# A change to a kernel

A Trainium2 kernel in raw Bass. Each change is traced through the code before it is run; then its result is given, and at the end why.

## The inputs

From the reference program:

~~~python
kernel_name = 'mk_vit_tower_d2_tok_img1024_r4_bfb637'
~~~

The reference program's inputs, by name, type and shape:

~~~text
x: float32 [16, 96, 96, 3]
L0_tok_W_proj: float32 [256, 768]
L0_tok_b_proj: float32 [256]
L0_tok_pos_emb: float32 [36, 256]
L0_attn_W_kqv: float32 [768, 256]
L0_ffn_Wp1: float32 [256, 128]
L0_ffn_bp1: float32 [128]
L0_ffn_Wp2: float32 [128, 8]
L0_ffn_bp2: float32 [8]
L0_ffn_W1: float32 [8, 256, 512]
L0_ffn_b1: float32 [8, 512]
L0_ffn_W2: float32 [8, 512, 256]
L0_ffn_b2: float32 [8, 256]
L0_ffn_Wo: float32 [256, 256]
L0_ffn_bo: float32 [256]
L1_attn_qkv_w: float32 [256, 768]
L1_attn_qkv_b: float32 [768]
L1_attn_out_w: float32 [256, 256]
L1_attn_out_b: float32 [256]
L1_attn_w1: float32 [256, 1024]
L1_attn_b1: float32 [1024]
L1_attn_w2: float32 [1024, 256]
L1_attn_b2: float32 [256]
L1_attn_g1: float32 [256]
L1_attn_be1: float32 [256]
L1_attn_g2: float32 [256]
L1_attn_be2: float32 [256]
L1_ffn_gate_w: float32 [8, 256]
L1_ffn_experts_gate_up: float32 [8, 704, 256]
L1_ffn_experts_down: float32 [8, 256, 352]
L1_ffn_shared_gate_w: float32 [704, 256]
L1_ffn_shared_up_w: float32 [704, 256]
L1_ffn_shared_down_w: float32 [256, 704]
L1_ffn_shared_expert_gate_w: float32 [1, 256]
~~~

## The kernel

This version passes the check below. Parts that the changes do not touch are left out, as marked.

~~~python
from contextlib import ExitStack
import numpy as np
import concourse.bass as bass
from concourse import mybir
F32 = mybir.dt.float32
F32R = mybir.dt.float32r
BF16 = mybir.dt.bfloat16
U32 = mybir.dt.uint32
ALU = mybir.AluOpType
ACT = mybir.ActivationFunctionType
AX = mybir.AxisListType
IMGS, SEQ, EMB, PATCH = 16, 36, 256, 768
TOK = IMGS * SEQ
CH = EMB // 128
HALVES = 2
# ... lines 16 to 21 stand in the diff
PAD = SLOT - SEQ
KP = PATCH // 128
EXP, FFN = 8, 512
PARTS = 3
# ... lines 26 to 40 left out
RT = 96
RC = HT // RT
# ... lines 43 to 47 left out
TILE = 128
TILES = (TOP * TOK + EXP * (TILE - 1)) // TILE
PER_EXPERT = -(-TOK // TILE)
XROWS = (EXP * PER_EXPERT + TILES - EXP) * TILE
# ... lines 52 to 69 left out
NORM_MM = counts_of(*((what, k) for k in (0, 1, 2, 4, 5) for what in ("mean", "variance")))
NORM_ACT = counts_of(("square", 0), ("root", 0), ("square", 1), ("root", 1), ("square", 2), ("root", TWICE),
                     ("root", 2), ("square", 4), ("root", 4), ("square", 5), ("root", 5))
NORM_DVE = counts_of(("centre", 0), ("scale", 0), ("centre", 1), ("scale", 1), ("centre", 2), ("scale", TWICE),
                     ("scale", 2), ("centre", 4), ("scale", 4), ("centre", 5), ("scale", 5))
NORM_BANK = ((0, 4), (7, 6), (6, 7), (6, 7), (6, 7), (4, 7))
# ... lines 76 to 87 left out
CONST = {}
# ... lines 89 to 91 left out
    CONST[_name] = (_at, _at + _n)
    _at += _n
NCONST = _at
CONST2 = {}
_at = 0
for _name, _n in (("before", RT), ("all", RT), ("least", PER_EXPERT), ("tiles", TILES), ("upto", EXP),
                  ("token", TOP * GROUPS), ("tile", TILES), ("limit", 1), ("spare", XROWS // TILE), ("step", 1)):
# ... lines 99 to 111 left out
def tower(nc, patches, w_proj, w_kqv, cols, consts, consts2, wp1, wp2, w1x, b1x, w2x, b2x, wo,
          qkv_w, kv_b, out_w, ffn_w1, ffn_w2, route_w, moe_gu, moe_down, out):
    with ExitStack() as ctx:
        def sb(name, shape, dt=F32, where=ctx):
            return where.enter_context(nc.sbuf_tensor(name, shape, dt))
# ... lines 117 to 134 left out
        cst = sb("cst", [128, NCONST])
# ... lines 136 to 145 left out
        rsums = sb("rsums", [128, 2, CH, 2 * SEQ])
# ... lines 147 to 155 left out
        pick = sb("pick", [8, HALVES, 8], U32)
# ... lines 157 to 159 left out
        bias_parts = sb("bias_parts", [PARTS * EXP, FFN + EMB], BF16)
        bias_raw = xs[0:PARTS * EXP].rearrange("p c n -> p (c n)")[:, 0:FFN + EMB]
        bias_off = rT[0:PARTS * EXP].rearrange("p c n -> p (c n)")[:, 0:FFN + EMB]
# ... lines 163 to 200 left out
        with ExitStack() as reg:
            w1s = sb("w1s", [128, 2, CH, FFN], where=reg)
# ... lines 203 to 210 left out
        with ExitStack() as reg:
            w1a = sb("w1a", [128, EXP, CH, FFN], where=reg)
# ... lines 213 to 239 left out
        tok_rows = [at("rows0", [RT, TOP, RC, ROW], 211264), at("rows1", [RT, TOP, RC, ROW], 65536)]
        yrow = at("yrow", [128, 2, EMB], 62336)
        acc = at("acc", [RT, GROUPS, EMB], 217440)
# ... lines 243 to 246 left out
        pad = at("pad", [128, EMB], 223584)
        pad_id = at("pad_id", [128, XROWS // TILE], 224640, U32)
        cst2 = at("cst2", [128, NCONST2], 227424)
        tri = at("tri", [RT, 2 * RT], 228640, BF16)
        chosen = at("chosen", [RT, GROUPS, TOP, EMB], 147520)
# ... lines 252 to 265 left out
        lgt = small("lgt", [RT, HALVES, RC, ROUTE])
        rmx = small("rmx", [RT, HALVES, RC, 8])
        rix = small("rix", [RT, HALVES, RC, 8], U32)
        rixf = small("rixf", [RT, HALVES, RC, TOP])
        rtok = small("rtok", [RT, HALVES, RC, ROUTE + 1])
        rex = small("rex", [RT, HALVES, RC, ROUTE + 1])
        rsum = small("rsum", [RT, HALVES, RC])
        mask = small("mask", [RT, HALVES, TOP, RC, EXP])
        msum = small("msum", [RT, HALVES, RC, EXP], BF16)
        sel = small("sel", [RT, HALVES, TOP, RC, EXP])
        rank_of = small("rank_of", [RT, HALVES, TOP, RC])
        place = small("place", [RT, HALVES, TOP, RC], U32)
        swt = small("swt", [RT, GROUPS])
        wts = small("wts", [RT, TOP, GROUPS])
# ... lines 280 to 288 left out
        def const2(name):
            return cst2[:, CONST2[name][0]:CONST2[name][1]]
        S = {}
        for name in (
            "alibi_in", "const_in", "kqv_in", "linear_in",
            "predictor_in", "bias_in", "route_in", "w1a_in", "w2a_in", "fw_in",
            "pool_setup", "bias_step", "bias_ready", "dve_step", "act_step",
            "patch_hi", "patch_lo", "tok_mm", "h_ready", "kq_hi", "kq_lo", "xn_hi", "xn_lo",
            "qk_mm", "q_ready", "kx_dve", "kx_act", "v_mm", "v_act", "v_dve",
# ... lines 298 to 304 stand in the diff
            "y_mm", "y_ready", "y_t", "yT_ready", "out_mm", "x_ready",
            "fw_hi", "fw_lo", "x_hi", "x_lo", "up_mm", "up_gelu", "hid_hi", "hid_lo", "ff_mm", "ff_added",
            "tri_ready", "pad_ready", "prefilled", "ids_ready",
            "route_mm", "routed", "r_exp", "x_turned", "row_act",
# ... lines 309 to 322 left out
        def half(t):
            return slice(t * HT, (t + 1) * HT)
        def img(i):
            return slice(i * SEQ, (i + 1) * SEQ)
        def slot(i):
            return slice(i * SEQ, i * SEQ + SLOT)
        def value_sums(o):
            return ps[:, 6, 0:2 * CH * 2 * SEQ].rearrange("p (o c n) -> p o c n", o=2, c=CH)[:, o]
        def padding(x):
            return x.rearrange("p c (i s) -> p c i s", s=SLOT)[:, :, :, SEQ:]
        def value_block(t, b, o):
            rows, i0 = slice(64 * o, 64 * o + 64), 8 * t + 4 * b
# ... lines 335 to 351 left out
        def group(g):
            return slice(RT * g, RT * g + RT)
        def turned(b):
            return ps[0:RT, b:b + 2, :].rearrange("p b n -> p (b n)")[:, 0:RC * EMB]
        def shared_out(e, g):
            return ps[0:RT, SHARED_BANK[e][g], 0:EMB]
        block = ctx.enter_context(nc.Block())
        @block.sync
        def _(sp):
            for k in range(KP):
                sp.dma_start(wp[:, k, :], w_proj[:, k, :]).then_inc(patch_in[k], 16)
                sp.dma_start(X[:, k, :], patches[:, k, :]).then_inc(patch_in[k], 16)
            small = CONST["alibi"][0]
            sp.dma_start(vec[:, :], cols).then_inc(S["const_in"], 16)
            sp.dma_start(cst[:, 0:small], consts[:, 0:small]).then_inc(S["const_in"], 16)
            sp.dma_start(cst2[:, :], consts2).then_inc(S["const_in"], 16)
            sp.dma_start(kqv[:, :, :], w_kqv).then_inc(S["kqv_in"], 16)
            sp.dma_start(cst[:, small:], consts[:, small:]).then_inc(S["alibi_in"], 16)
# ... lines 370 to 376 stand in the diff
            sp.dma_start(fw1[:, :, :], ffn_w1).then_inc(S["fw_in"], 16)
            sp.dma_start(fw2[:, :, :], ffn_w2).then_inc(S["fw_in"], 16)
            sp.wait_ge(S["pad_ready"], 1)
            sp.dma_start(xd.rearrange("(b p) f -> p b f", p=TILE)[:, :, 0:EMB],
                         pad[:, :].unsqueeze(1).to_broadcast([TILE, XROWS // TILE, EMB])).then_inc(S["prefilled"], 16)
            sp.wait_ge(S["f1_mm"], PAIRS)
            sp.wait_ge(S["f2_mm"], PAIRS)
            for j in range(3):
                load_weights(sp, j)
            sp.wait_ge(S["y_mm"], PAIRS)
            load_weights(sp, 3)
            sp.wait_ge(S["ff_mm"], HALVES * DC)
            for j in range(4, 7):
                load_weights(sp, j)
            def load_rows(t):
                if t >= ROWS_AHEAD:
                    sp.wait_ge(S["x_t"], t - ROWS_AHEAD + 1)
                if t >= ROW_SLOTS:
                    sp.wait_ge(y_out[(t - ROW_SLOTS) % Y_SEMS], 16 * ((t - ROW_SLOTS) // Y_SEMS + 1))
                b = sp.value_load(table[1:2, t:t + 1], min_val=0, max_val=XROWS // TILE - 1)
                sp.dma_start(xrow[t % ROW_SLOTS][:, :], xd[bass.ds(b * TILE, TILE), :])\
                  .then_inc(row_in[t % ROWS_AHEAD], 16)
            for t in range(HALVES):
                sp.wait_ge(x_out[t], 16 * TOP * RC)
            sp.wait_ge(S["routed"], DONE["table", 1])
            for t in range(TILES):
                load_rows(t)
            for b in range(Y_SEMS):
                sp.wait_ge(y_out[b], 16 * (TILES // Y_SEMS))
            for c in range(RC):
                rows = slice(2 * RT * c, 2 * RT * c + 2 * RT)
                sp.dma_start(chosen[:, 2 * c:2 * c + 2, :, :].rearrange("p g k f -> p g (k f)"),
                             yd[TOP * rows.start:TOP * rows.stop, :].rearrange("(g p k) f -> p g (k f)", p=RT, k=TOP))\
                  .then_inc(y_in[c], 16)
            for c in range(RC):
                sp.wait_ge(S["mixed"], c + 1)
                sp.dma_start(out[2 * RT * c:2 * RT * c + 2 * RT, :].rearrange("(g p) f -> p g f", p=RT),
                             acc[:, 2 * c:2 * c + 2, :]).then_inc(S["stored"], 16)
            sp.wait_ge(S["stored"], 16 * RC)
        @block.gpsimd
        def _(pool):
            pool.dma_start(wp1_sb[:, :, :], wp1).then_inc(S["predictor_in"], 16)
            pool.dma_start(wp2_sb[:, :], wp2).then_inc(S["predictor_in"], 16)
            for part in range(PARTS):
                rows = slice(EXP * part, EXP * part + EXP)
                pool.dma_start(bias_raw[rows, 0:FFN], b1x).then_inc(S["bias_in"], 16)
                pool.dma_start(bias_raw[rows, FFN:], b2x).then_inc(S["bias_in"], 16)
            pool.dma_start(route_sb[:, :, :], route_w).then_inc(S["route_in"], 16)
            pool.memset(eps_twice[:, :], EPS * EPS)
            pool.memset(eps[:, :], EPS).then_inc(S["pool_setup"], 1)
            pool.memset(xn[:, :, TOK:], 0.0).then_inc(S["pool_setup"], 1)
            pool.memset(q[:, :, TOK:], 0.0).then_inc(S["pool_setup"], 1)
# ... lines 429 to 469 stand in the diff
            pool.tensor_tensor(kv_lo, qkv[:, :, EMB:], kv_hi[:, :, :].bitcast(F32), ALU.subtract)\
                .then_inc(S["kv_lo"], 1)
            pool.wait_ge(S["pv_mm"], PAIRS)
            pool.wait_ge(S["fw_in"], 32)
            n = 0
            for raw, upper, lower in ((fw1, fw1_hi, fw1_lo), (fw2, fw2_hi, fw2_lo)):
                for k in range(CH):
                    width = raw.shape[1] // CH
                    part = slice(k * width, (k + 1) * width)
# ... lines 479 to 483 left out
            def split_weights(j):
                done = sum(PIECES) * j
                for part in range(2):
# ... lines 487 to 489 left out
                    for i in range(PIECES[part]):
                        piece = slice(width * i, width * i + width)
# ... lines 492 to 495 left out
            pool.wait_ge(S["f1_mm"], PAIRS)
            pool.wait_ge(S["f2_mm"], PAIRS)
            pool.memset(vx[:, :, :, 128:], 1.0).then_inc(S["pool_setup"], 1)
            pool.memset(padding(xp_hi).bitcast(F32), 0.0).then_inc(S["pool_setup"], 1)
            pool.memset(padding(xp_lo).bitcast(F32), 0.0).then_inc(S["pool_setup"], 1)
            pool.wait_ge(S["x_lo"], HALVES)
            tokens = const2("token")[0:RT, :].rearrange("p (k t c) -> p k t c", k=TOP, t=HALVES)
# ... lines 503 to 506 left out
            def dispatch(t, n):
# ... lines 508 to 514 left out
                pool.indirect_dma_start(xd, bass.IndirectOffsetOnAxis(place[:, t, k, c:c + 1], 0), tok_rows[t][:, k, c, :],
# ... lines 516 to 522 left out
            for t in range(TILES):
                pool.wait_ge(S["t_y"], t + 1)
                pool.indirect_dma_start(yd, bass.IndirectOffsetOnAxis(xrow[t % ROW_SLOTS][:, EMB:EMB + 1].bitcast(U32), 0),
                                        yrow[:, t % 2, :], None).then_inc(y_out[t % Y_SEMS], 16)
        @block.scalar
        def _(act):
            steps = [0]
            def link(ins):
                steps[0] += 1
                ins.then_inc(S["act_step"], 1)
                act.wait_ge(S["act_step"], steps[0])
            def square(k, t):
                act.wait_ge(norm_dve[t], NORM_DVE["centre", k])
                act.activation(sq[:, :, half(t)], xc[:, :, half(t)], ACT.Square).then_inc(norm_act[t], 1)
            def inverse_root(k, t):
                act.wait_ge(norm_mm[t], NORM_MM["variance", k])
                link(act.activation(rstd[:, half(t)], ps[:, NORM_BANK[k][t], 0:HT], ACT.Ln, bias=eps[:, :]))
                act.activation(rstd[:, half(t)], rstd[:, half(t)], ACT.Exp, scale=-0.5).then_inc(norm_act[t], 1)
            def inverse_root_twice(t):
                act.wait_ge(norm_mm[t], NORM_MM["variance", 2])
                link(act.activation(sq[:, 0, half(t)], ps[:, NORM_BANK[2][t], 0:HT], ACT.Ln, bias=eps_twice[:, :],
# ... lines 544 to 546 left out
            for k in range(1, KP):
                act.wait_ge(patch_in[k], 32)
                act.activation(X_hi[:, k, :], X[:, k, :], ACT.Copy)
                act.activation(wp_hi[:, k, :], wp[:, k, :], ACT.Copy).then_inc(S["patch_hi"], 1)
            act.wait_ge(S["kqv_in"], 16)
            act.activation(kq_hi[:, :, :], kqv[:, :, 0:2 * EMB], ACT.Copy).then_inc(S["kq_hi"], 1)
            act.wait_ge(S["pool_setup"], 3)
            for t in range(HALVES):
                square(0, t)
            for t in range(HALVES):
                inverse_root(0, t)
            for t in range(HALVES):
                act.wait_ge(norm_dve[t], 2)
                act.activation(xn_hi[:, :, half(t)], xn[:, :, half(t)], ACT.Copy).then_inc(S["xn_hi"], 1)
            act.wait_ge(S["const_in"], 48)
            for t in range(HALVES):
                act.wait_ge(S["qk_mm"], 2 * t + 1)
                act.activation(q[:, :, half(t)], ps[:, 4 * t + 2:4 * t + 4, 0:HT], ACT.Copy,
                               scale=float(EMB) ** -0.5).then_inc(S["q_ready"], 1)
                act.wait_ge(S["qk_mm"], 2 * t + 2)
                for g in range(CHH):
# ... lines 568 to 580 stand in the diff
                    act.wait_ge(S["pv_mm"], p - 1)
                src = ps[:, 4:6, :].rearrange("p b (j i s) -> p (b j) i s", j=4, i=2)
                for i in range(2):
                    last = act.activation(pT[:, p % 2, :, i, :], src[:, :, i, 0:SEQ], ACT.Copy)
                last.then_inc(S["pT_ready"], 1)
            def invert_sums(p):
                act.wait_ge(S["pv_mm"], p + 1)
                if p >= 2:
# ... lines 589 to 598 stand in the diff
                    if p >= 2:
# ... lines 600 to 608 stand in the diff
                   .then_inc(S["p1_act"], 1)
            def predictor_exp(t):
                act.wait_ge(S["p2_logit"], t + 1)
                act.activation(ex8[:, t, :], lg[:, t, :], ACT.Exp, bias=nmx[:, t:t + 1],
                               accum_out=sm8[:, t:t + 1]).then_inc(S["p2_exp"], 1)
            def one_hot_columns(t):
                act.wait_ge(S["hot_mm"], t + 1)
                act.activation(hotT[:, 8 * t:8 * t + 8, :], ps[0:PARTS * EXP, NORM_BANK[1][t], 64:72].unsqueeze(2)
                               .to_broadcast([PARTS * EXP, 8, SLOT]), ACT.Copy).then_inc(S["hot_columns"], 1)
            act.preload_act_table_set("gelu_and_others")
# ... lines 619 to 624 stand in the diff
            act.preload_act_table_set("gelu_and_others")
            def second_matrix(p):
                act.wait_ge(S["pick_ready"], p // HPAIRS + 1)
                if p >= 2:
                    act.wait_ge(S["f2_mm"], p - 1)
                r = (2 * p + 1) % 8
                e = act.value_load(pick[r:r + 1, p // HPAIRS, 0:1], min_val=0, max_val=EXP - 1)
                act.activation(w2s[:, p % 2, :, :], w2a[:, bass.ds(e, 1), :, :], ACT.Copy).then_inc(S["w2_copied"], 1)
            act.wait_ge(S["w2a_in"], 32)
            act.wait_ge(S["pad_ready"], 1)
            with nc.allow_non_contiguous_dma(reason="one number a row"):
                act.dma_start(xd.rearrange("(b p) f -> p b f", p=TILE)[:, :, EMB], pad_id[:, :].bitcast(F32))\
                   .then_inc(S["prefilled"], 16)
            for p in range(PAIRS + 3):
                if p >= 3:
                    act.wait_ge(S["f2_mm"], p - 2)
                    if p >= 5:
                        act.wait_ge(S["f2_t"], p - 4)
                    act.activation(rr[:, (p - 3) % 2, :], ps[:, 4, 0:EMB], ACT.Copy).then_inc(S["f2_ready"], 1)
                if p < PAIRS:
                    act.wait_ge(S["f1_mm"], p + 1)
                    if p >= 2:
                        act.wait_ge(S["f1_t"], p - 1)
                    act.activation(hg[:, p % 2, :], ps[:, p % 2, :], ACT.Gelu).then_inc(S["f1_gelu"], 1)
# ... lines 649 to 660 left out
                if p == PAIRS + 1:
                    square(2, 0)
            inverse_root_twice(0)
            inverse_root(2, 0)
# ... lines 665 to 671 left out
            square(2, 1)
            def split_weights(j, part):
                act.wait_ge(raw_in[j % RAW_SEMS], 32 * (j // RAW_SEMS + 1))
                _, hi, raw = weight_part(j, part)
                act.activation(hi, raw, ACT.Copy).then_inc(S["w_hi"], 1)
            for p in range(PAIRS + 3):
# ... lines 678 to 680 left out
                if p == 0:
                    inverse_root_twice(1)
                    inverse_root(2, 1)
# ... lines 684 to 720 left out
            def high_part(n):
# ... lines 722 to 724 left out
                act.activation(hid[e][0][0:r, m, half(t)], hraw[e][0:r, m, half(t)], ACT.Copy).then_inc(S["h_hi"], 1)
# ... lines 726 to 786 left out
            def weigh(t):
# ... lines 788 to 790 left out
                act.activation(yrow[:, t % 2, :], ps[:, 6 + t % 2, 0:EMB], ACT.Copy).then_inc(S["t_y"], 1)
# ... lines 792 to 809 left out
        def _(dve):
            steps = [0]
            def link(ins):
                steps[0] += 1
                ins.then_inc(S["dve_step"], 1)
                dve.wait_ge(S["dve_step"], steps[0])
            def centre(k, t, src):
                dve.wait_ge(norm_mm[t], NORM_MM["mean", k])
                mean = ps[:, NORM_BANK[k][t], 0:HT].unsqueeze(1).to_broadcast([128, CH, HT])
                dve.tensor_tensor(xc[:, :, half(t)], src[:, :, half(t)], mean, ALU.subtract).then_inc(norm_dve[t], 1)
            def scale(k, t, out_ap, gain=None):
                dve.wait_ge(norm_act[t], NORM_ACT["root", k])
                by = (sq[:, 0, half(t)] if k == TWICE else rstd[:, half(t)]).unsqueeze(1).to_broadcast([128, CH, HT])
                dve.wait_ge(norm_dve[t], NORM_DVE["centre", 2 if k == TWICE else k])
                if gain is None:
                    dve.tensor_tensor(out_ap[:, :, half(t)], xc[:, :, half(t)], by, ALU.mult).then_inc(norm_dve[t], 1)
                else:
                    g, b = gain
                    link(dve.tensor_tensor(out_ap[:, :, half(t)], xc[:, :, half(t)], by, ALU.mult))
                    for c in range(CH):
                        last = dve.tensor_scalar(out_ap[:, c, half(t)], out_ap[:, c, half(t)], col(g, c), col(b, c),
                                                 ALU.mult, ALU.add)
# ... lines 832 to 843 left out
            dve.wait_ge(S["const_in"], 48)
            link(dve.tensor_scalar(bo3[:, :], col("bo", 0, CH), 0.3, None, ALU.mult))
            for t in range(HALVES):
                dve.wait_ge(S["tok_mm"], t + 1)
                for c in range(CH):
                    pos = col("pos", c * SEQ, SEQ).unsqueeze(1).to_broadcast([128, HT // SEQ, SEQ])
                    dve.scalar_tensor_tensor(
                        out=h[:, c, half(t)].rearrange("p (i s) -> p i s", s=SEQ),
                        in0=ps[:, 4 * t + 2 + c, 0:HT].rearrange("p (i s) -> p i s", s=SEQ),
                        scalar=col("b_proj", c), in1=pos, op0=ALU.add, op1=ALU.add).then_inc(S["h_ready"], 1)
            for t in range(HALVES):
                dve.wait_ge(S["h_ready"], CH * (t + 1))
                centre(0, t, h)
# ... lines 857 to 862 left out
            for t in range(HALVES):
                dve.wait_ge(S["qk_mm"], 2 * t + 2)
                link(dve.tensor_copy(sq[:, 0, half(t)], ps[:, 4 * t, 0:HT]))
                for g in range(CHH):
# ... lines 867 to 874 stand in the diff
                    last = dve.tensor_copy(dst, src)
                last.then_inc(S["v_dve"], 1)
            def scores_max(p):
                dve.wait_ge(S["score_mm"], p + 1)
# ... lines 879 to 881 left out
                link(dve.tensor_tensor(sc[:, p % 2, :].rearrange("p (b n) -> p b n", b=2),
                                       ps[:, b0:b0 + 2, 0:CHH * SEQ],
                                       const("alibi").rearrange("p (b n) -> p b n", b=2), ALU.add))
# ... lines 885 to 905 stand in the diff
                link(dve.max(mx8[:, t, :], lg[:, t, :]))
                dve.tensor_scalar(nmx[:, t:t + 1], mx8[:, t, 0:1], -1.0, None, ALU.mult).then_inc(S["p2_logit"], 1)
            def predictor_pick(t):
                dve.wait_ge(S["p2_exp"], t + 1)
                link(dve.reciprocal(rs8[:, t:t + 1], sm8[:, t:t + 1]))
# ... lines 911 to 916 stand in the diff
                   .then_inc(S["hot_ready"], 1)
            def residual(t):
                for c in range(CH):
                    last = dve.scalar_tensor_tensor(out=xs[:, c, half(t)], in0=xn[:, c, half(t)],
                                                    scalar=bo3[:, c:c + 1], in1=h[:, c, half(t)], op0=ALU.add,
                                                    op1=ALU.add)
                link(last)
            def add_ffn(t):
                dve.wait_ge(S["wo_mm"], t + 1)
                b = OUT_BANK[t]
                dve.scalar_tensor_tensor(out=h[:, :, half(t)], in0=ps[:, b:b + 2, 0:HT], scalar=0.3,
                                         in1=xs[:, :, half(t)], op0=ALU.mult, op1=ALU.add)\
# ... lines 929 to 931 left out
            dve.wait_ge(S["w1a_in"], 16)
            def first_matrix(p):
                dve.wait_ge(S["pick_ready"], p // HPAIRS + 1)
                if p == 0:
                    dve.wait_ge(S["pv_mm"], PAIRS)
                if p >= 2:
# ... lines 938 to 949 stand in the diff
                    scale(1, 1, xn)
                if p >= 4:
                    dve.wait_ge(S["f2_t"], p - 3)
# ... lines 953 to 957 left out
                if 1 <= p <= PAIRS:
                    dve.wait_ge(S["f1_t"], p)
                    if p >= 3:
                        dve.wait_ge(S["f2_mm"], p - 2)
                    dve.tensor_copy(hgT[:, (p - 1) % 2, :, :],
                                    ps[:, 2 + (p - 1) % 2, :].rearrange("p (k n) -> p k n", k=FC))\
                       .then_inc(S["f1_T_ready"], 1)
# ... lines 965 to 970 left out
                if p == PAIRS:
                    centre(2, 0, h)
            def slots(t):
                dve.wait_ge(norm_dve[t], NORM_DVE["scale", TWICE])
                dve.wait_ge(S["pool_setup"], 8)
# ... lines 976 to 988 left out
            def query_min(t):
                dve.wait_ge(S["lq_mm"], t + 1)
                for c in range(CH):
                    last = dve.tensor_scalar(xs[:, c, half(t)], ps[:, QUERY_BANK[t] + c, 0:HT], col("bq", c), 0.0,
                                             ALU.add, ALU.min)
                last.then_inc(S["lq_min"], 1)
            def query_sum(t):
                dve.wait_ge(S["lq_exp"], t + 1)
                dve.wait_ge(S["lq_relu"], t + 1)
                dve.tensor_tensor(q[:, :, half(t)], q[:, :, half(t)], xs[:, :, half(t)], ALU.add)\
# ... lines 999 to 1001 left out
                for c in range(CH):
                    last = dve.tensor_scalar(xs[:, c, half(t)], rT[:, c, half(t)], col("out_b", c), None, ALU.add)
                link(last)
# ... lines 1005 to 1010 left out
            def keys(p):
# ... lines 1012 to 1017 left out
                dve.tensor_tensor(kf[:, p % 2, 0:EMB], kv[:, 0:EMB], kvb[:, 0:EMB], ALU.add).then_inc(S["k_ready"], 1)
                dve.tensor_tensor(vx[:, p % 2, :, 0:128], kv[:, EMB:].rearrange("p (c n) -> p c n", c=CH),
                                  kvb[:, EMB:].rearrange("p (c n) -> p c n", c=CH), ALU.add).then_inc(S["v2_ready"], 1)
                dve.wait_ge(S["k_ready"], p + 1)
                dve.tensor_scalar(ke[:, p % 2, 0:EMB], kf[:, p % 2, 0:EMB], 0.0, None, ALU.min).then_inc(S["k_min"], 1)
            def keys_sum(p):
                dve.wait_ge(S["k_exp"], p + 1)
                dve.scalar_tensor_tensor(out=kf[:, p % 2, 0:EMB], in0=kf[:, p % 2, 0:EMB], scalar=0.0,
                                         in1=ke[:, p % 2, 0:EMB], op0=ALU.max, op1=ALU.add).then_inc(S["kf_ready"], 1)
# ... lines 1027 to 1179 left out
                dve.tensor_copy(two[:, 0:1], const2("step")[0:EXP, :])
# ... lines 1181 to 1223 left out
            def add_shared(e, g):
                dve.wait_ge(S["down_mm"] if e == 0 else S["last_mm"], g + 1)
                dve.scalar_tensor_tensor(out=acc[:, g, :], in0=shared_out(e, g), scalar=swt[:, g:g + 1],
                                         in1=acc[:, g, :], op0=ALU.mult, op1=ALU.add).then_inc(S["acc_done"], 1)
# ... lines 1228 to 1266 left out
            for c in range(RC):
                dve.wait_ge(y_in[c], 16)
                for k in range(TOP):
                    for g in (2 * c, 2 * c + 1):
                        last = dve.scalar_tensor_tensor(out=acc[:, g, :], in0=chosen[:, g, k, :], scalar=wts[:, k, g:g + 1],
                                                        in1=acc[:, g, :], op0=ALU.mult, op1=ALU.add)
                    if k < TOP - 1:
                        link(last)
                last.then_inc(S["mixed"], 1)
        @block.tensor
        def _(pe):
# ... lines 1278 to 1282 left out
            def mean(k, t, src):
                for c in range(CH):
                    last = pe.matmul(ps[:, NORM_BANK[k][t], 0:HT], ones_mean, src[:, c, half(t)], start=(c == 0),
                                     stop=(c == CH - 1))
                last.then_inc(norm_mm[t], 1)
            def variance(k, t):
                pe.wait_ge(norm_act[t], NORM_ACT["square", k])
                for c in range(CH):
                    last = pe.matmul(ps[:, NORM_BANK[k][t], 0:HT], ones_mean, sq[:, c, half(t)], start=(c == 0),
                                     stop=(c == CH - 1))
                last.then_inc(norm_mm[t], 1)
# ... lines 1294 to 1297 left out
            for k in range(KP):
# ... lines 1299 to 1302 left out
                for t in range(HALVES):
                    for m in range(CH):
                        bank, part = ps[:, 4 * t + 2 + m, 0:HT], slice(128 * m, 128 * m + 128)
# ... lines 1306 to 1312 left out
            pe.wait_ge(S["const_in"], 48)
            for t in range(HALVES):
                pe.wait_ge(S["h_ready"], CH * (t + 1))
                mean(0, t, h)
            for t in range(HALVES):
                variance(0, t)
            pe.wait_ge(S["kq_lo"], 1)
            for t in range(HALVES):
                pe.wait_ge(S["xn_hi"], t + 1)
                for at in (CH, 0):
                    for step in range(3):
                        if step == 2:
                            pe.wait_ge(S["xn_lo"], t + 1)
                        w, x = ((kq_hi, xn_hi), (kq_lo, xn_hi), (kq_hi, xn_lo))[step]
                        for m in range(CH):
                            part = slice(128 * (at + m), 128 * (at + m) + 128)
                            for k in range(CH):
# ... lines 1330 to 1350 stand in the diff
                if p >= 2:
                    pe.wait_ge(S["row_max"], p - 1)
                for c in range(CH):
                    for i in range(2):
                        a = 2 * p + i
                        t, o = a // 8, (a % 8) * SEQ
                        last = pe.matmul(ps[64 * i:64 * i + 64, 2 * (p % 2) + c, 0:CHH * SEQ], q[:, c, slot(a)],
                                         kx[:, t, c, :, o:o + SEQ], start=True, stop=True)
# ... lines 1359 to 1364 stand in the diff
                for j in range(HEADS // 2):
                    last = pe.transpose(ps[:, 4 + j // 4, 128 * (j % 4):128 * (j % 4) + 128], pr[:, j, :], ident)
                last.then_inc(S["prob_mm"], 1)
            def values(p):
                pe.wait_ge(S["pT_ready"], p + 1)
                if p == 0:
                    pe.wait_ge(S["v_act"], HALVES)
                    pe.wait_ge(S["v_dve"], HALVES)
                if p >= 1:
                    pe.wait_ge(S["attn_scaled"], p)
                for c in range(CH):
                    for i in range(2):
                        for j in range(4):
                            o = 2 * SEQ * c + SEQ * i
                            pe.matmul(ps[32 * j:32 * j + 32, 6, o:o + SEQ], vbd[:, 2 * p + i, 4 * c + j, :],
                                      pT[:, p % 2, 4 * c + j, i, :], start=True, stop=True)
                for c in range(CH):
                    for j in range(4):
                        o = 2 * SEQ * (CH + c)
# ... lines 1384 to 1401 stand in the diff
                pe.wait_ge(norm_dve[t], 4)
                for k in range(CH):
                    last = pe.matmul(ps[:, NORM_BANK[1][t], 0:8], wp1_sb[:, k, :],
                                     xn[:, k, half(t)].rearrange("p (i s) -> p i s", s=SEQ)[:, :, SEQ - 1],
                                     start=(k == 0), stop=(k == CH - 1))
                last.then_inc(S["p1_mm"], 1)
# ... lines 1408 to 1411 left out
                pe.matmul(ps[0:8, NORM_BANK[1][t], 32:40], act8[:, t, :], wp2_sb[:, :], start=True, stop=True)\
                  .then_inc(S["p2_mm"], 1)
            def turn_hot(t):
# ... lines 1415 to 1426 stand in the diff
                r = 2 * p % 8
                first_expert[p] = pe.value_load(pick[r:r + 1, p // HPAIRS, 0:1], min_val=0, max_val=EXP - 1)
            def up_weights(p, i, k):
                return w1s[:, p % 2, k, :] if i else w1a[:, bass.ds(first_expert[p], 1), k, :]
# ... lines 1431 to 1445 stand in the diff
                                     start=False, stop=True)
                last.then_inc(S["f1_mm"], 1)
            def turn_rows(p):
                pe.wait_ge(S["f1_gelu"], p + 1)
                if p >= 2:
                    pe.wait_ge(S["f1_T_ready"], p - 1)
                for k in range(FC):
                    part = slice(128 * k, 128 * k + 128)
                    last = pe.transpose(ps[:, 2 + p % 2, part], hg[:, p % 2, part], ident)
                last.then_inc(S["f1_t"], 1)
            def rows_down(p):
                pe.wait_ge(S["f1_T_ready"], p + 1)
                pe.wait_ge(S["w2_copied"], p + 1)
                if p >= 1:
                    pe.wait_ge(S["f2_ready"], p)
                for i in range(2):
                    pe.matmul(ps[64 * i:64 * i + 64, 4, 0:EMB], hotT[:, 2 * p + i, :], bias_parts[:, FFN:], start=True,
# ... lines 1463 to 1467 left out
                last.then_inc(S["f2_mm"], 1)
            def turn_out(p):
                pe.wait_ge(S["f2_ready"], p + 1)
# ... lines 1471 to 1474 left out
                last.then_inc(S["f2_t"], 1)
            def reasoned(t):
                if t == 0:
                    pe.wait_ge(S["w2a_in"], 32)
                pe.wait_ge(S["r_ready"], HPAIRS * (t + 1))
# ... lines 1480 to 1482 left out
            for p in range(PAIRS + 3):
# ... lines 1484 to 1494 left out
                if p == 0:
                    variance(1, 1)
                if p == 1:
                    predictor_up(1)
                if p == 3:
                    turn_hot(1)
# ... lines 1501 to 1517 left out
            def keys_values(p):
                if p % HPAIRS == 0:
                    pe.wait_ge(S["slotted"], p // HPAIRS + 1)
# ... lines 1521 to 1562 left out
            def linear_out(t):
                if t == 0:
                    pe.wait_ge(S["linear_in"], 48)
                pe.wait_ge(S["yT_ready"], HPAIRS * (t + 1))
# ... lines 1567 to 1655 left out
            def ranks(t):
                pe.wait_ge(S["routed"], DONE["mask", t])
                if t == 0:
                    pe.wait_ge(S["tri_ready"], 1)
# ... lines 1660 to 1846 left out
    part = np.arange(128)[:, None] // HD
# ... lines 1848 to 1897 left out
~~~

## The check

Each version is built for the chip and then run in the instruction-level simulator with its race detector on. The run must end, and the outputs must be finite and agree with the reference within bounds. A version can fail by a data race, a semaphore race, a deadlock, NaN or inf, wrong values, a read of memory that it has not written, or a refusal by the build. The simulator fills memory that was never written with NaN and refuses most reads of bytes that still belong to an earlier tile. The race detector takes semaphore waits and drains, with what follows from them, as order. Queue order serves between TensorE's matmuls and transposes, except in the row-tile case below; on another engine it does not order a compute instruction's write after an earlier compute instruction's read, whatever the distance. It also counts as data races, when nothing orders them, two engines on one PSUM bank and 32-partition quadrant, reads included; two matmuls from different row tiles of one tiling mode into one bank and quadrant; and two Pool instructions in which different Q7 cores both read or both write the same 16 partitions, the cores being counted from each operand's start partition. A wait on an engine's compute instruction covers its earlier compute instructions. Most reads of SBUF or PSUM bytes last written under another tensor's name are refused, padding included.

## Change 1, to the kernel above

~~~diff
--- before.py
+++ after.py
@@ -16,6 +16,7 @@
 HT = TOK // HALVES
 PAIRS = IMGS // 2
 HPAIRS = PAIRS // HALVES
+ON_ACT = PAIRS - 2
 HEADS, HD = 16, 16
 CHH = 128 // HD
 SLOT = 64
@@ -298,7 +299,7 @@
             "score_mm", "row_max", "shifted", "prob_ready", "prob_mm", "pT_ready", "pv_mm", "inverted",
             "attn_scaled", "attn_added",
             "p1_mm", "p1_act", "p2_mm", "p2_logit", "p2_exp", "pick_ready", "hot_ready", "hot_mm", "hot_columns",
-            "w1_copied", "w2_copied", "f1_mm", "f1_gelu", "f1_t", "f1_T_ready", "f2_mm", "f2_ready", "f2_t",
+            "w1_copied", "w1_second", "w2_copied", "f1_mm", "f1_gelu", "f1_t", "f1_T_ready", "f2_mm", "f2_ready", "f2_t",
             "r_ready", "wo_mm", "ffn_added",
             "kv_hi", "kv_lo", "slot_hi", "slotted", "lq_mm", "lq_min", "lq_relu", "lq_exp", "lq_ready",
             "kv_mm", "k_ready", "k_min", "k_exp", "kf_ready", "v2_ready", "state_mm", "state_ready",
@@ -370,7 +371,7 @@
             sp.dma_start(w1a[:, :, :, :], w1x).then_inc(S["w1a_in"], 16)
             sp.dma_start(w2a[:, :, :, :], w2x).then_inc(S["w2a_in"], 16)
             sp.dma_start(wo_sb[:, :, :], wo).then_inc(S["w2a_in"], 16)
-            sp.wait_ge(S["score_mm"], PAIRS)
+            sp.wait_ge(S["pick_ready"], 1)
             sp.dma_start(qkv[:, :, :], qkv_w).then_inc(S["linear_in"], 16)
             sp.dma_start(kvb[:, :], kv_b.partition_broadcast(128)).then_inc(S["linear_in"], 16)
             sp.dma_start(wout[:, :, :], out_w).then_inc(S["linear_in"], 16)
@@ -429,41 +430,46 @@
             pool.wait_ge(S["kq_hi"], 1)
             pool.tensor_tensor(kq_lo[:, :, :], kqv[:, :, 0:2 * EMB], kq_hi[:, :, :].bitcast(F32), ALU.subtract)\
                 .then_inc(S["kq_lo"], 1)
+            def bias_step(n):
+                part, step = divmod(n, 3)
+                later = cst[0:PARTS * EXP, CONST["later"][0] + part:CONST["later"][0] + part + 1]
+                if step == 0:
+                    ins = pool.tensor_copy(bias_parts[:, :], bias_raw)
+                elif step == 1:
+                    ins = pool.tensor_scalar(bias_off, bias_parts[:, :], later, None, ALU.mult)
+                else:
+                    ins = pool.tensor_tensor(bias_raw, bias_raw, bias_off, ALU.add)
+                ins.then_inc(S["bias_step"], 1)
+                pool.wait_ge(S["bias_step"], n + 1)
             pool.wait_ge(S["tok_mm"], HALVES)
+            pool.wait_ge(S["bias_in"], 2 * 16 * PARTS)
+            pool.wait_ge(S["const_in"], 48)
+            for n in range(3):
+                bias_step(n)
             pool.memset(vbd[:, :, :, :], 0.0).then_inc(S["pool_setup"], 1)
             pool.memset(prob[:, :, :, :], 0.0).then_inc(S["pool_setup"], 1)
-            steps = 0
-            pool.wait_ge(S["bias_in"], 2 * 16 * PARTS)
-            pool.wait_ge(S["const_in"], 48)
-            for part in range(PARTS - 1):
-                later = cst[0:PARTS * EXP, CONST["later"][0] + part:CONST["later"][0] + part + 1]
-                for step in range(3):
-                    if step == 0:
-                        ins = pool.tensor_copy(bias_parts[:, :], bias_raw)
-                    elif step == 1:
-                        ins = pool.tensor_scalar(bias_off, bias_parts[:, :], later, None, ALU.mult)
-                    else:
-                        ins = pool.tensor_tensor(bias_raw, bias_raw, bias_off, ALU.add)
-                    ins.then_inc(S["bias_step"], 1)
-                    steps += 1
-                    pool.wait_ge(S["bias_step"], steps)
-            pool.tensor_copy(bias_parts[:, :], bias_raw).then_inc(S["bias_ready"], 1)
-            pool.tensor_copy(tri[:, :], cst2[0:RT, 0:2 * RT]).then_inc(S["tri_ready"], 1)
-            pool.memset(pad[:, :], 0.0).then_inc(S["bias_step"], 1)
-            pool.wait_ge(S["bias_step"], steps + 1)
-            pool.tensor_copy(pad_id[:, :], const2("spare")).then_inc(S["pad_ready"], 1)
+            pool.wait_ge(S["kx_dve"], HALVES)
+            bias_step(3)
             for p in range(PAIRS + 3):
                 if p < PAIRS:
                     pool.wait_ge(S["row_max"], p + 1)
                     s = sc[:, p % 2, :].rearrange("p (h k) -> p h k", k=SEQ)
                     pool.tensor_tensor(s, s, top[:, p % 2, :].unsqueeze(2).to_broadcast([128, HEADS, SEQ]),
                                        ALU.subtract).then_inc(S["shifted"], 1)
+                if p < 2:
+                    bias_step(4 + p)
+                if p == 2:
+                    pool.tensor_copy(bias_parts[:, :], bias_raw).then_inc(S["bias_ready"], 1)
                 if p >= 3:
                     d = p - 3
                     toks = slice(2 * d * SEQ, 2 * (d + 1) * SEQ)
                     pool.wait_ge(S["attn_scaled"], d + 1)
                     pool.tensor_tensor(h[:, :, toks], h[:, :, toks], attn[:, d % 2, :, :], ALU.add)\
                         .then_inc(S["attn_added"], 1)
+            pool.tensor_copy(tri[:, :], cst2[0:RT, 0:2 * RT]).then_inc(S["tri_ready"], 1)
+            pool.memset(pad[:, :], 0.0).then_inc(S["bias_step"], 1)
+            pool.wait_ge(S["bias_step"], 3 * (PARTS - 1) + 1)
+            pool.tensor_copy(pad_id[:, :], const2("spare")).then_inc(S["pad_ready"], 1)
             pool.wait_ge(S["linear_in"], 48)
             pool.tensor_copy(kv_hi[:, :, :], qkv[:, :, EMB:]).then_inc(S["kv_hi"], 1)
             pool.wait_ge(S["kv_hi"], 1)
@@ -568,13 +574,14 @@
                     last = act.activation(kx[:, t, 1, g, :], ps[:, 4 * t + 1, 0:HT], ACT.Copy,
                                           scale=const("head")[:, g:g + 1])
                 last.then_inc(S["kx_act"], 1)
-            act.wait_ge(S["pool_setup"], 5)
-            for t in range(HALVES):
+            def value_blocks(t):
                 act.wait_ge(S["v_mm"], t + 1)
                 for o in range(2):
                     dst, src = value_block(t, 0, o)
                     last = act.activation(dst, src, ACT.Copy)
                 last.then_inc(S["v_act"], 1)
+            act.wait_ge(S["pool_setup"], 5)
+            value_blocks(0)
             def turned_probs(p):
                 act.wait_ge(S["prob_mm"], p + 1)
                 if p >= 2:
@@ -589,10 +596,16 @@
                     act.wait_ge(S["attn_scaled"], p - 1)
                 link(act.activation(rsums[:, p % 2, :, :], value_sums(1), ACT.Ln))
                 act.activation(rsums[:, p % 2, :, :], rsums[:, p % 2, :, :], ACT.Exp, scale=-1.0).then_inc(S["inverted"], 1)
-            for p in range(PAIRS + 3):
-                if 2 <= p < PAIRS + 2:
+            for p in range(PAIRS + 2):
+                if p >= 2:
                     turned_probs(p - 2)
-                if p >= 3:
+                if p == 1:
+                    value_blocks(1)
+                if p == PAIRS:
+                    square(1, 0)
+                if p == PAIRS + 1:
+                    inverse_root(1, 0)
+                if 3 <= p < ON_ACT + 3:
                     invert_sums(p - 3)
                 if p < PAIRS:
                     act.wait_ge(S["shifted"], p + 1)
@@ -600,9 +613,6 @@
                         act.wait_ge(S["prob_mm"], p - 1)
                     act.activation(prob[:, p % 2, :, 0:SEQ], sc[:, p % 2, :].rearrange("p (h k) -> p h k", k=SEQ),
                                    ACT.Exp).then_inc(S["prob_ready"], 1)
-                if p == PAIRS:
-                    square(1, 0)
-            inverse_root(1, 0)
             def predictor_gelu(t):
                 act.wait_ge(S["p1_mm"], t + 1)
                 act.activation(act8[:, t, :], ps[:, NORM_BANK[1][t], 0:8], ACT.Gelu, bias=col("bp1"))\
@@ -619,6 +629,11 @@
             predictor_gelu(0)
             act.preload_act_table_set("natural_log_exp_and_others")
             predictor_exp(0)
+            act.wait_ge(S["pick_ready"], 1)
+            act.wait_ge(S["pv_mm"], PAIRS)
+            act.wait_ge(S["w1a_in"], 16)
+            e = act.value_load(pick[1:2, 0, 0:1], min_val=0, max_val=EXP - 1)
+            act.activation(w1s[:, 0, 1, :], w1a[:, bass.ds(e, 1), 1, :], ACT.Copy).then_inc(S["w1_second"], 1)
             square(1, 1)
             one_hot_columns(0)
             inverse_root(1, 1)
@@ -867,8 +882,7 @@
                     last = dve.tensor_scalar(kx[:, t, 0, g, :], sq[:, 0, half(t)], const("head")[:, g:g + 1], None,
                                              ALU.mult)
                 last.then_inc(S["kx_dve"], 1)
-            dve.wait_ge(S["pool_setup"], 5)
-            for t in range(HALVES):
+            def value_blocks(t):
                 dve.wait_ge(S["v_mm"], t + 1)
                 for o in range(2):
                     dst, src = value_block(t, 1, o)
@@ -885,21 +899,29 @@
                 dve.tensor_reduce(top[:, p % 2, :], sc[:, p % 2, :].rearrange("p (h k) -> p h k", k=SEQ), AX.X,
                                   ALU.max).then_inc(S["row_max"], 1)
             def scale_values(p):
-                dve.wait_ge(S["inverted"], p + 1)
+                if p < ON_ACT:
+                    dve.wait_ge(S["inverted"], p + 1)
                 if p >= 2:
                     dve.wait_ge(S["attn_added"], p - 1)
+                if p >= ON_ACT:
+                    dve.wait_ge(S["pv_mm"], p + 1)
+                    link(dve.reciprocal(rsums[:, p % 2, :, :], value_sums(1)))
                 dve.tensor_tensor(attn[:, p % 2, :, :], value_sums(0), rsums[:, p % 2, :, :], ALU.mult)\
                    .then_inc(S["attn_scaled"], 1)
             dve.wait_ge(S["alibi_in"], 16)
             for p in range(PAIRS + 3):
                 if p < PAIRS:
                     scores_max(p)
-                if p == PAIRS:
-                    centre(1, 0, h)
-                if p == PAIRS + 2:
+                if p == 0:
+                    dve.wait_ge(S["pool_setup"], 5)
+                if p < HALVES:
+                    value_blocks(p)
+                if p == PAIRS + 1:
                     scale(1, 0, xn)
                 if p >= 3:
                     scale_values(p - 3)
+                if p == PAIRS - 1:
+                    centre(1, 0, h)
             def predictor_logits(t):
                 dve.wait_ge(S["p2_mm"], t + 1)
                 link(dve.tensor_tensor(lg[:, t, :], ps[0:8, NORM_BANK[1][t], 32:40], col("bp2", 0, EXP)[0:8], ALU.add))
@@ -911,6 +933,7 @@
                 link(dve.tensor_scalar(pr8[:, t, :], ex8[:, t, :], rs8[:, t:t + 1], None, ALU.mult))
                 link(dve.max(mx8[:, t, :], pr8[:, t, :]))
                 dve.max_index(pick[:, t, :], mx8[:, t, :], pr8[:, t, :]).then_inc(S["pick_ready"], 1)
+            def one_hot(t):
                 dve.wait_ge(S["pick_ready"], t + 1)
                 link(dve.tensor_copy(pickf[:, t:t + 1], pick[:, t, 0:1]))
                 dve.tensor_scalar(hot[:, t, :], const("iota")[0:8, :], pickf[:, t:t + 1], None, ALU.is_equal)\
@@ -938,12 +961,15 @@
                     dve.wait_ge(S["f1_mm"], p - 1)
                 r = (2 * p + 1) % 8
                 e = dve.value_load(pick[r:r + 1, p // HPAIRS, 0:1], min_val=0, max_val=EXP - 1)
-                dve.tensor_copy(w1s[:, p % 2, :, :], w1a[:, bass.ds(e, 1), :, :]).then_inc(S["w1_copied"], 1)
+                part = slice(0, 1 if p == 0 else CH)
+                dve.tensor_copy(w1s[:, p % 2, part, :], w1a[:, bass.ds(e, 1), part, :]).then_inc(S["w1_copied"], 1)
             first_matrix(0)
+            one_hot(0)
             centre(1, 1, h)
             for p in range(PAIRS + 4):
                 if p == 3:
                     predictor_pick(1)
+                    one_hot(1)
                 if p + 1 < PAIRS:
                     first_matrix(p + 1)
                 if p == 0:
@@ -1330,21 +1356,21 @@
                                 last = pe.matmul(ps[:, 4 * t + at + m, 0:HT], w[:, k, part], x[:, k, half(t)],
                                                  start=(step == 0 and k == 0), stop=(step == 2 and k == CH - 1))
                     last.then_inc(S["qk_mm"], 1)
-            pe.wait_ge(S["pool_setup"], 3)
-            for t in range(HALVES):
+            def value_rows(t, part):
                 pe.wait_ge(S["q_ready"], t + 1)
-                for n in range(8):
+                for n in range(4 * part, 4 * part + 4):
                     i, at = 8 * t + n, 128 * (n % 4)
                     for o in range(2):
                         for k in range(CH):
                             last = pe.matmul(ps[64 * o:64 * o + 64, 4 * t + 2 + n // 4, at:at + 128],
                                              xn[:, k, slot(i)], kqv[:, k, 2 * EMB + 128 * o:2 * EMB + 128 * o + 128],
                                              start=(k == 0), stop=(k == CH - 1))
-                last.then_inc(S["v_mm"], 1)
+                if part == 1:
+                    last.then_inc(S["v_mm"], 1)
             def scores(p):
-                if p == 0:
+                if p % HPAIRS == 0:
                     for name in ("q_ready", "kx_dve", "kx_act"):
-                        pe.wait_ge(S[name], HALVES)
+                        pe.wait_ge(S[name], p // HPAIRS + 1)
                 if p == 1:
                     pe.wait_ge(S["v_act"], 1)
                     pe.wait_ge(S["v_dve"], 1)
@@ -1359,6 +1385,9 @@
                 last.then_inc(S["score_mm"], 1)
             def turn_probs(p):
                 pe.wait_ge(S["prob_ready"], p + 1)
+                if p == 0:
+                    pe.wait_ge(S["kx_dve"], HALVES)
+                    pe.wait_ge(S["kx_act"], HALVES)
                 if p >= 1:
                     pe.wait_ge(S["pT_ready"], p)
                 pr = prob[:, p % 2, :, :].rearrange("p (j o) s -> p j (o s)", o=2)
@@ -1384,18 +1413,6 @@
                         last = pe.matmul(ps[32 * j:32 * j + 32, 6, o:o + 2 * SEQ], const("ones"),
                                          pT[:, p % 2, 4 * c + j, :, :], start=True, stop=True)
                 last.then_inc(S["pv_mm"], 1)
-            for p in range(PAIRS + 3):
-                if p < PAIRS:
-                    scores(p)
-                if 2 <= p <= PAIRS + 1:
-                    turn_probs(p - 2)
-                if p >= 3:
-                    values(p - 3)
-                if p == PAIRS - 1:
-                    pe.wait_ge(S["attn_added"], HPAIRS)
-                    mean(1, 0, h)
-                if p == PAIRS + 1:
-                    variance(1, 0)
             def predictor_up(t):
                 if t == 0:
                     pe.wait_ge(S["predictor_in"], 32)
@@ -1415,12 +1432,30 @@
                 pe.wait_ge(S["hot_ready"], t + 1)
                 pe.transpose(ps[0:PARTS * EXP, NORM_BANK[1][t], 64:72], hot[:, t, :], ident[0:8, 0:8])\
                   .then_inc(S["hot_mm"], 1)
-            predictor_up(0)
+            pe.wait_ge(S["pool_setup"], 3)
+            scores(0)
+            value_rows(0, 0)
+            value_rows(0, 1)
+            value_rows(1, 0)
+            scores(1)
+            value_rows(1, 1)
+            for p in range(2, PAIRS + 3):
+                if p < PAIRS:
+                    scores(p)
+                if p <= PAIRS + 1:
+                    turn_probs(p - 2)
+                if p == PAIRS + 2:
+                    predictor_up(0)
+                if p >= 3:
+                    values(p - 3)
+                if p == PAIRS - 1:
+                    pe.wait_ge(S["attn_added"], HPAIRS)
+                    mean(1, 0, h)
+                if p == PAIRS:
+                    variance(1, 0)
             predictor_down(0)
             pe.wait_ge(S["attn_added"], PAIRS)
             mean(1, 1, h)
-            turn_hot(0)
-            pe.wait_ge(S["bias_ready"], 1)
             first_expert = {}
             def load_expert(p):
                 pe.wait_ge(S["pick_ready"], p // HPAIRS + 1)
@@ -1431,15 +1466,21 @@
             def down_weights(p, i, k):
                 return w2s[:, p % 2, k, :] if i else w2a[:, bass.ds(first_expert[p], 1), k, :]
             def rows_up(p):
-                pe.wait_ge(S["w1_copied"], p + 1)
                 if p >= 2:
                     pe.wait_ge(S["f1_gelu"], p - 1)
                 if p == HPAIRS - 1:
                     pe.wait_ge(norm_dve[1], 4)
                 for k in range(CH):
+                    if p == 0 and k == 1:
+                        turn_hot(0)
+                        pe.wait_ge(S["w1_second"], 1)
                     for i in range(2):
+                        if k == 0 and i == 1:
+                            pe.wait_ge(S["w1_copied"], p + 1)
                         pe.matmul(ps[64 * i:64 * i + 64, p % 2, :], xn[:, k, slot(2 * p + i)],
                                   up_weights(p, i, k), start=(k == 0), stop=False)
+                if p == 0:
+                    pe.wait_ge(S["bias_ready"], 1)
                 pe.wait_ge(S["hot_columns"], p // HPAIRS + 1)
                 for i in range(2):
                     last = pe.matmul(ps[64 * i:64 * i + 64, p % 2, :], hotT[:, 2 * p + i, :], bias_parts[:, 0:FFN],
~~~

### Trace

1. Hunks in order.
   - `ON_ACT = PAIRS - 2` = 6, and semaphore `w1_second` is added.
   - SP loads `qkv`, `kvb` and `wout` after `pick_ready` >= 1 instead of `score_mm` >= 8.
   - Pool: the bias splitting becomes `bias_step(n)`, spread over the attention loop. `tri`, `pad` and `pad_id` move behind that loop.
   - ACT: `value_blocks(1)`, `square(1, 0)` and `inverse_root(1, 0)` enter the loop. Sums are inverted for pairs 0 to 5 only. A new copy fills `w1s[:, 0, 1, :]`.
   - DVE: value blocks enter the loop, `reciprocal` serves pairs 6 and 7, `scale` moves earlier, `one_hot` is split off, and `first_matrix(0)` copies half.
   - PE: `value_rows` is split in parts and interleaved with `scores`; `predictor_up(0)` moves into the loop; the waits inside `rows_up` move.

2. Pool counts. Steps 0, 1, 2 run before the memsets, step 3 after `kx_dve`, and steps 4 and 5 at p = 0 and 1. Each waits `n + 1`, so `bias_step` is 6. The pad memset makes it 7, and the wait is `3 * (PARTS - 1) + 1` = 7. `bias_ready` follows at p = 2, after step 5 was waited for. `bias_raw` lies in `xs`, which DVE rewrites in `residual`. Before that DVE has passed `attn_added` waits up to 6, and those Pool adds come after the last bias copy. This closes.

3. Could the early attention order deadlock? PE runs `scores(0)`, then `value_rows(0, 0)` and `(0, 1)`, giving `v_mm` 1. Next is `value_rows(1, 0)`, which waits `q_ready` 2, then `scores(1)`, which waits `v_act` 1 and `v_dve` 1, then `value_rows(1, 1)`, giving `v_mm` 2. ACT does `value_blocks(0)` before its loop and `value_blocks(1)` at p = 1. DVE does `scores_max(0)`, `value_blocks(0)`, `scores_max(1)`, `value_blocks(1)`. Every wait is fed by something earlier in that chain, and `pool_setup` 5 needs only `tok_mm`, DMAs and bias steps. No cycle.

4. Banks in that stretch. `scores(0)` writes banks 0 and 1, whose readers are covered by `kx_dve` 1 and `kx_act` 1. Half 0's values go to banks 2 and 3, after `q_ready` 1. `scores(1)` reuses 2 and 3 after both value copies. Half 1's values go to 6 and 7 after `q_ready` 2. `turn_probs(0)` writes 4 and 5 after `kx_dve` 2 and `kx_act` 2. `values(0)` writes 6 after `v_act` 2 and `v_dve` 2. All are ordered.

5. Image 7 has `slot(7)` = columns 252 to 315, which crosses into half 1 at 288. Is `q` there ready for `scores(3)`, which now waits for nothing at p = 3? `value_rows(1, 0)` waited `q_ready` 2 earlier on the same engine. For `xn`, PE waited `xn_hi` 2 and `xn_lo` 2 in the key/query products. Both reads are covered.

6. Loop end.
   - p = 7: PE runs `values(4)` and `mean(1, 0)` after `attn_added` 4; DVE runs `scale_values(4)`, then `centre(1, 0)`.
   - p = 8: ACT runs `turned_probs(6)`, `square(1, 0)`, then inverts pair 5; PE runs `values(5)`, `variance(1, 0)`.
   - p = 9: ACT runs `inverse_root(1, 0)`; DVE runs `scale(1, 0, xn)`, then pair 6.
   - p = 10: PE runs `predictor_up(0)`, then `values(7)`, which needs `attn_scaled` 7, given at DVE p = 9.

   This runs through.

7. `dve.reciprocal(rsums[:, p % 2, :, :], value_sums(1))`: for p = 6 it overwrites slot 0, which DVE itself read for pair 4. DVE queue order does not settle a write after a read. The wait `attn_added` >= 5 precedes it, and Pool gave that after waiting `attn_scaled` 5, the completion of pair 4's multiply. For p = 7, `attn_added` 6 does the same. One PSUM input into SBUF is legal on VectorE, and `link` orders the following read.

8. The new ACT copy into `w1s[:, 0, 1, :]` waits `pick_ready` 1, `pv_mm` 8 and `w1a_in` 16. Row 1 of `pick` is the right one for pair 0's second image. `first_matrix(2)` rewrites those bytes after `f1_mm` 1, and PE had waited `w1_second` before that product. The write and its source are ordered.

9. The wait moved in `rows_up`. Before, `pe.wait_ge(S["w1_copied"], p + 1)` stood ahead of all products. Now, for p = 0, k = 0, i = 0, the first matmul runs with no such wait. Its operand is `up_weights(0, 0, 0)`, which for i = 0 is `w1a[:, bass.ds(first_expert[p], 1), k, :]`, the DMA-loaded tensor itself, not the copy. The wait stands only at `if k == 0 and i == 1:`, one matmul later.

10. What else could order PE after the `w1a` DMA, whose completion is `w1a_in` 16? DVE waits it at `dve.wait_ge(S["w1a_in"], 16)`, directly ahead of `first_matrix`, so `w1_copied` carried it. ACT waits it before `w1_second`, which PE meets only at k = 1. Does `pick_ready` 1 in `load_expert` carry it? The call of `predictor_pick(0)` is not printed. The definitions end around line 929, and the two unprinted lines before the `w1a_in` wait are where logits and pick would stand, which puts `pick_ready` ahead of the wait. ACT likewise takes `pick_ready` before its own `w1a_in` wait.

11. Other PE waits by then include `attn_added` 8 (Pool never waits `w1a_in`), `prob_ready`, `pT_ready`, `p1_act`, `norm_dve[0]`, `norm_act[0]`. None descends from `w1a_in`. `square(1, 1)` on ACT does, but its `variance(1, 1)` is called inside PE's loop after the unprinted lines that should hold `rows_up(0)`. SP issues `w1a` before the bias and `qkv` loads, but the Trainium skill's DMA page says that same-queue DMAs are not ordered by completion, and `alibi_in`, whose load SP issues before `w1a`, proves nothing of it. Lines 1484 to 1494 are left out; nothing printed there or in `load_expert` waits `w1a_in`.

12. Remaining spots. `turn_hot(0)` between products writes bank 7 while bank 0's group is open, and `hot_ready` comes from `one_hot(0)`, right after `first_matrix(0)`, so no cycle. `bias_ready` precedes the bias product. SP's later trigger `pick_ready` 1 follows all of `scores_max`, so it is stricter than before. Pool reaches its `linear_in` wait only after `attn_added` 8 and `pad_ready`.

13. Weighing: the one fault that the printed lines show is PE's read of `w1a` at pair 0, i = 0, k = 0, unordered with the DMA that fills it. The data would probably have landed by then in time, so values need not go wrong, but the race detector goes by waits. The forecast is a data race on `w1a`, unless an unprinted PE line waits for `w1a_in`.

Verdict before the run: it fails with a data race (chance of passing: 15 in 100).

### Result

The version failed with a data race.

~~~text
RaceCondition: Single-core race (core 0)
READ(w1a) without proper synchronization with prior op WRITE(w1a) that updates w1a_in to 16, but this READ only waited on w1a_in >= 0. The prior op is SDMA packets on HWDGE queue of SP (qSPDynamicHW) engines 0,1,2,3,4,5,6,7,8,9,10,11,12,13,14,15 (#17 on engine 0).
Prior Instruction I-139 :  SP DMACopy out=[dt.float32@w1a_set:[[8192, 128], [1, 8192]]] in=[dt.float32@w1x_set:[[8192, 128], [1, 8192]]] queue=qSPDynamicHW mode=Copy oob_is_err=True cce_op=AluOpType.bypass single_packet=False ant_dge_precooked=True  update:S[w1a_in]+=16
Current Instruction I-3232 :  PE Matmult out=[dt.float32@ps_set:[[4096, 64], [1, 512]]] in=[dt.float32@w1a_set:R[PE_tmp_3230][[8192, 128], [1, 512]], dt.float32@xn_set:[[1208, 128], [1, 64]]] start_tensor_calc=True stop_tensor_calc=False tile_size=(128, 64) tile_position=(0, 0) 
~~~

## Trying a fix

Steps 9 to 11 found this fault. I-3232 is PE's first product of pair 0, i = 0, k = 0, reading `w1a` while having waited `w1a_in` >= 0; I-139 is SP's load, which raises `w1a_in` to 16. Only `w1_copied` 1 had carried that count, and it now stands one product later.

~~~diff
--- before.py
+++ after.py
@@ -1467,4 +1467,6 @@
                 return w2s[:, p % 2, k, :] if i else w2a[:, bass.ds(first_expert[p], 1), k, :]
             def rows_up(p):
+                if p == 0:
+                    pe.wait_ge(S["w1a_in"], 16)
                 if p >= 2:
                     pe.wait_ge(S["f1_gelu"], p - 1)
~~~

PE now waits `w1a_in` 16 itself before the first product of pair 0, and every later read of `w1a` on PE follows that wait. SP issues the load without depending on PE at that point, and nothing else raises the semaphore, so no deadlock or count error arises. The reordered copies, banks and bias steps were traced as ordered; a second hidden race, behind left-out lines, remains the main risk. Chance of passing: 77 in 100.

The patched version passed the check.

The passing run confirms that the missing `w1a_in` order was the fault and that the check finds no second one; the patched version was not run on a chip. The wait cures it. It gives up no overlap that was safe, since the product it holds back reads `w1a` itself. Moving `pe.wait_ge(S["w1_copied"], p + 1)` back to the head would also mend it, but would tie that product to DVE's copy again.

## Why change 1 failed

The deciding rule stands in the DMA page of the Trainium skill: only the full semaphore increment shows that the data has landed. Before the change `pe.wait_ge(S["w1_copied"], p + 1)` headed `rows_up`, and DVE made that copy after its own wait for the load. By the rule a chip could multiply stale weights; being far from the load makes that improbable, but orders nothing (not run).

The trace in hindsight. Step 9 decided it, with step 10's tracing of `w1a_in`.

- Step 1: that `square(1, 0)` enters the ACT loop is false, since it already stood there under `if p == PAIRS:`; it only moves ahead of the inversion. Nothing rests on it.
- Step 3: "needs only `tok_mm`, DMAs and bias steps" is false, since Pool also waits for `kq_hi` first. No cycle follows.
- Step 5: "waits for nothing at p = 3" is false: `scores(3)` waits for `row_max` 2. The `q_ready` argument stands.
- Step 11: "SP issues `w1a` before the bias and `qkv` loads" is false for the bias, which `pool.dma_start(bias_raw...)` loads.

Step 10 placed `predictor_pick(0)` by guess, in lines that are not printed. Step 11 rested on unprinted PE lines, and step 2 on the unprinted call of `residual`. The message settles the first two doubts: no `w1a_in` wait reached PE. The pass of the patched version shows no race behind the third.

To carry over. When a wait is moved past an instruction, check what else that wait carried, such as the DMA completion of a copy's source, and whether the instruction now ahead of it needs that order, as one that reads the source directly does.
